# A change to a kernel

A Trainium2 kernel in raw Bass. Each change is traced through the code before it is run; then its result is given, and at the end why.

## The inputs

From the reference program:

~~~python
kernel_name = 'mk_adaln_ffn_d1_seqx_r4_5d8ffc'
~~~

The reference program's inputs, by name, type and shape:

~~~text
x: float32 [2, 1024, 256]
cond_2048: float32 [2, 512]
L0_cond_q_weight: float32 [256, 256]
L0_cond_k_weight: float32 [256, 256]
L0_cond_v_weight: float32 [256, 256]
L0_cond_w_weight: float32 [256, 256]
L0_cond_u_weight: float32 [256, 256]
L0_ffn_weight: float32 [256, 256]
L0_ffn_bias: float32 [256]
L0_ffn_delta_w: float32 [256, 8]
L0_ffn_delta_act: float32 [1]
~~~

## The kernel

This version passes the check below. Parts that the changes do not touch are left out, as marked.

~~~python
from contextlib import ExitStack
import math
import concourse.bass as bass
from concourse import mybir
ALU = mybir.AluOpType
ACT = mybir.ActivationFunctionType
AXIS_X = mybir.AxisListType.X
F32 = mybir.dt.float32
BF16 = mybir.dt.bfloat16
I32 = mybir.dt.int32
P = 128
BANK = 512
BANKS = 8
Q_PART = [0, 0, 0, 1, 1, 2]
K_PART = [0, 1, 2, 0, 1, 0]
SAFE_SCORE = 64.0
TWO_BF16_ONES = 1.0 + 0x3F80 / 2.0 ** 23
LN_EPS = 1e-5
DEMOD_EPS = 1e-8
QUANT_BLOCK = 32
FP4_MAX = 6.0
TINY = 1e-30
EXPONENT_MASK = 0x7F800000
ROUND_MAGIC = 1.5 * 2.0 ** 22
DELTA_BETA = 4.0
DELTA_RANGE = 0.5
def adaln_ffn_program(nc, x, cond, q_weight, k_weight, v_weight, w_weight, u_weight,
                      ffn_weight, ffn_bias, ffn_delta_w, ffn_delta_act, out):
    B, S, H = x.shape
    NH = 16
    D = H // NH
    SCALE = float(D) ** -0.5
    C = H // P
    KT = S // P
    PAIRS = B * C
    G = 4
    HALVES = P // (G * D)
    QH = S // BANK
    NB = H // QUANT_BLOCK
    SEG = len(Q_PART)
    STACK = SEG * D
    HEAD_W = 2 * D
    S_BUFS = 3
    P_BUFS = 4
    assert H % P == 0 and HALVES == 2 and QH == 2 and G * HEAD_W == P and STACK + 2 <= P
    STEPS = HALVES * QH * KT
    PIECES = [(k, j, 2) for k in range(STEPS - 1) for j in (0, 2)] + [(STEPS - 1, j, 1) for j in range(G)]
    NPIECES = len(PIECES)
    assert NPIECES % S_BUFS == 0 and STEPS % P_BUFS == 0
    U = B * KT // 2
    CHUNKS = HALVES * QH
    pieces_before = [sum(1 for q in PIECES if q[0] < k) for k in range(STEPS + 1)]
    order = [("wT_raw", m) for m in range(5)] + [("sums", 0), ("sums", 1)]
    order += [("xT", 0, kc, half) for kc in range(C) for half in range(2)]
    order += [("qk", r, m, half) for r in range(C) for m in range(2) for half in range(QH)]
    order += [("xT", 1, kc, half) for kc in range(C) for half in range(2)]
    order += [("v", 0, i) for i in range(KT // 2)] + [("wT", 0, 0), ("wT", 0, 1), ("skip", 0), ("norm", 0)]
    order += [("qk", 2, m, half) for m in range(2) for half in range(QH)] + [("norm", 1), ("ffn",)]
    order += [("qk", 3, m, half) for m in range(2) for half in range(QH)] + [("norm", 2)]
    order += [("v", 1, 0), ("v", 1, 1), ("wT", 1, 0), ("wT", 1, 1), ("v", 1, 2), ("norm", 3), ("v", 1, 3), ("bound",), ("skip", 1)]
    job = {name: n for n, name in enumerate(order)}
    assert B == 2 and C == 2
    def job_xT(b, kc, half):
        return job["xT", b, kc, half]
    def job_qk(r, m, half):
        return job["qk", r, m, half]
    def job_wT(b, m):
        return job["wT", b, m]
    def job_v(b, i):
        return job["v", b, i]
    def job_skip(b):
        return job["skip", b]
    def job_norm(r):
        return job["norm", r]
    JOB_BOUND, JOB_FFN = job["bound",], job["ffn",]
    ctx = ExitStack()
    with ctx:
        def sb(name, shape, dt):
            return ctx.enter_context(nc.sbuf_tensor(name, shape, dt))
        def sem(name):
            return ctx.enter_context(nc.semaphore(name))
        probs = sb("probs", [P, P_BUFS * G * BANK], F32)
        x_sb = probs[:, 0:B * KT * H].rearrange("p (b k h) -> p b k h", b=B, k=KT)
        w_raw = probs[:, B * KT * H:B * KT * H + 5 * C * H].rearrange("p (m c i) -> p m c i", m=5, c=C)
        attn_T = sb("attn_T", [P, PAIRS, S], F32)
        qk_f32 = attn_T[:, 0:2, :]
        qk_rest = attn_T[:, 2:4, :]
        xn_T = sb("xn_T", [P, C, B * S], F32)
        wqk_T = sb("wqk_T", [P, 2, C, H], F32)
        wv_T = sb("wv_T", [P, C, H], F32)
        ww_T = sb("ww_T", [P, B, C, H], F32)
        w_skip = sb("w_skip", [P, B, C, H], F32)
        ffn_w3 = sb("ffn_w3", [P, 3, C, H], BF16)
        styles = sb("styles", [P, B, H], F32)
        style_cols = sb("style_cols", [P, 2, C, B], F32)
        style_sq = sb("style_sq", [P, 2, C, B], F32)
        diag = sb("diag", [P, B, 2, C, P], F32)
        v_sb = sb("v_sb", [P, PAIRS, KT, P], F32)
        x_res = sb("x_res", [P, B, KT, H], F32)
        ffn_tmp = sb("ffn_tmp", [P, 4, C * H], F32)
        v_cur = sb("v_cur", [P, HALVES, KT, G, HEAD_W], F32)
        parts = sb("parts", [P, 2, 2, 3, S], BF16)
        parts_dram = nc.dram_tensor("parts_dram", [PAIRS, 2, 3, P, S], BF16, kind="Internal").ap()
        stacks = sb("stacks", [P, 2, HALVES * G * S // 2], F32)
        q_stack, k_stack = (stacks[:, m, :].bitcast(BF16).rearrange("p (a j t) -> p a j t", a=HALVES, j=G)
                            for m in range(2))
        fin = sb("fin", [P, 4, BANK], F32)
        squares = fin[:].rearrange("p a n -> p (a n)").bitcast(BF16).rearrange("p (a m t) -> p a m t", a=2, m=2)
        x_res_flat = x_res[:].rearrange("p b k h -> p (b k h)")
        w_sq = x_res_flat[:, 0:5 * C * H].rearrange("p (m c o) -> p m c o", m=5, c=C)
        wu_T = x_res_flat[:, 5 * C * H:(5 + B) * C * H].rearrange("p (b c o) -> p b c o", b=B, c=C)
        ident = sb("ident", [P, P], F32)
        ident_bf = sb("ident_bf", [P, P], BF16)
        head_ones = sb("head_ones", [P, G, P // D], BF16)
        ones_col = sb("ones_col", [P, 1], F32)
        bias_bc = sb("bias_bc", [P, H], F32)
        demod = sb("demod", [P, 4, 5 * C * B], F32)
        bn6 = sb("bn6", [P, B, KT, 6], F32)
        mean_var = sb("mean_var", [P, B, KT, 2], F32)
        ln = sb("ln", [P, 4, B * KT], F32)
        delta = sb("delta", [P, 2, C * NB + 1], F32)
        small = sb("small", [P, 4, 2 * NB], F32)
        norms = sb("norms", [P, PAIRS], F32)
        bound = sb("bound", [PAIRS, 3, P], F32)
        wait_taker = sb("wait_taker", [P, 1], F32)
        block_pow2 = sb("block_pow2", [P, 2, 2 * NB], F32)
        quarter = sb("quarter", [P, 1], F32)
        flag = sb("flag", [P, 1], I32)
        neg_max = sb("neg_max", [P, 3, G * KT], F32)
        max_parts = sb("max_parts", [P, 2, G * KT], BF16)
        max_rows = sb("max_rows", [2 * G * KT, P], BF16)
        ps = ctx.enter_context(nc.psum_tensor("ps", [P, BANKS, BANK], F32))
        e_val = stacks[:, 0, 0:2 * BANK].rearrange("p (a n) -> p a n", a=2)
        e_magic = stacks[:, 0, 2 * BANK:4 * BANK].rearrange("p (a n) -> p a n", a=2)
        e_fp4 = stacks[:, 0, 4 * BANK:6 * BANK].rearrange("p (a n) -> p a n", a=2)
        e_q = stacks[:, 1, 0:BANK].bitcast(BF16).rearrange("p (a n) -> p a n", a=2)
        e_qT = stacks[:, 1, 2 * BANK:3 * BANK].bitcast(BF16).rearrange("p (a n) -> p a n", a=2)
        e_ffn = stacks[:, 1, 3 * BANK:5 * BANK].rearrange("p (a n) -> p a n", a=2)
        e_y = stacks[:, 1, 5 * BANK:7 * BANK].rearrange("p (a n) -> p a n", a=2)
        w_loaded, x_loaded, cond_loaded, ffn_loaded = (sem(n) for n in ("w_loaded", "x_loaded", "cond_loaded", "ffn_loaded"))
        qk_w_loaded, cols_loaded, x_b1_loaded = (sem(n) for n in ("qk_w_loaded", "cols_loaded", "x_b1_loaded"))
        parts_stored = [sem(f"parts_stored{i}") for i in range(PAIRS)]
        consts_made = sem("consts_made")
        x_styled = sem("x_styled")
        x_b1_styled = sem("x_b1_styled")
        styles_squared = sem("styles_squared")
        demod_root = sem("demod_root")
        demod_done = sem("demod_done")
        diag_made = sem("diag_made")
        var_ready = sem("var_ready")
        var_root = sem("var_root")
        normed = sem("normed")
        job_done = sem("job_done")
        evacuated = [sem(f"evacuated{i}") for i in range(BANKS)]
        split_done = sem("split_done")
        delta_ready = sem("delta_ready")
        delta_read = sem("delta_read")
        ffn_quantised = sem("ffn_quantised")
        squared = sem("squared")
        norms_ready = sem("norms_ready")
        bound_ok = sem("bound_ok")
        count_done = sem("count_done")
        flag_ready = sem("flag_ready")
        guard_rows = sem("guard_rows")
        stack_loaded = [sem(f"stack_loaded{i}") for i in range(HALVES)]
        v_ready = sem("v_ready")
        scores_ready = sem("scores_ready")
        exp_done = sem("exp_done")
        pv_done = sem("pv_done")
        chunk_read = sem("chunk_read")
        chunk_stored = [sem(f"chunk_stored{i}") for i in range(2)]
        row_scores = sem("row_scores")
        row_max = sem("row_max")
        max_split = sem("max_split")
        max_turned = sem("max_turned")
        max_copied = sem("max_copied")
        max_stored = sem("max_stored")
        attn_over = sem("attn_over")
        x_again = sem("x_again")
        x_biased = sem("x_biased")
        cond_ready = sem("cond_ready")
        cond_read = sem("cond_read")
        rounded = sem("rounded")
        fp4_ready = sem("fp4_ready")
        last_quantised = sem("last_quantised")
        last_y_ready = sem("last_y_ready")
        ffn_copied = sem("ffn_copied")
        quant_ready = sem("quant_ready")
        turned = sem("turned")
        turned_copied = sem("turned_copied")
        ffn_ready = sem("ffn_ready")
        y_ready = sem("y_ready")
        out_stored = [sem(f"out_stored{i}") for i in range(2)]
        dve_step = sem("dve_step")
        pool_step = sem("pool_step")
        act_step = sem("act_step")
        def demod_cols(stage):
            return slice(0, 2 * C * B) if stage == 0 else slice(2 * C * B, 5 * C * B)
        def demod_col(m, c, b):
            i = (m * C + c) * B + b
            return demod[:, 2, i:i + 1]
        def free_bank(pe, n):
            if n >= BANKS:
                pe.wait_ge(evacuated[n % BANKS], n // BANKS)
        def wait_evacuated(engine, n):
            engine.wait_ge(evacuated[n % BANKS], n // BANKS + 1)
        def blocks(ap):
            return ap.rearrange("p (n i) -> p n i", i=QUANT_BLOCK)
        def spread(ap):
            return ap.unsqueeze(2).to_broadcast([P, 2 * NB, QUANT_BLOCK])
        block = ctx.enter_context(nc.Block())
        @block.sync
        def _(sp):
# ... lines 214 to 224 left out
            sp.dma_start(ffn_tmp[:, 0, :].rearrange("p (c i) -> p c i", c=C),
                         ffn_weight.rearrange("(c p) i -> p c i", p=P)).then_inc(ffn_loaded, 16)
            sp.dma_start(delta[:, 0, 0:C * NB].rearrange("p (c n) -> p c n", c=C),
                         ffn_delta_w.rearrange("(c p) n -> p c n", p=P)).then_inc(ffn_loaded, 16)
            sp.dma_start(delta[:, 0, C * NB:C * NB + 1],
                         ffn_delta_act.rearrange("(o n) -> o n", o=1).partition_broadcast(P)).then_inc(ffn_loaded, 16)
            sp.dma_start(bias_bc[:], ffn_bias.rearrange("(o n) -> o n", o=1).partition_broadcast(P)).then_inc(ffn_loaded, 16)
            def load_stacks(r, a):
                for m, which in ((0, Q_PART), (1, K_PART)):
                    stack = q_stack if m == 0 else k_stack
                    for s in range(SEG):
                        sp.dma_start(stack[s * D:(s + 1) * D, a, :, :],
                                     parts_dram[r, m, which[s], a * G * D:(a + 1) * G * D, :].rearrange("(j d) t -> d j t", j=G)
                                     ).then_inc(stack_loaded[a], 16)
            def store_parts(r):
                sp.wait_ge(split_done, 2 * (r + 1))
                sp.dma_start(parts_dram[r].rearrange("m i p s -> p (m i) s"),
                             parts[:, r % 2, :, :, :].rearrange("p m i s -> p (m i) s")).then_inc(parts_stored[r], 16)
# ... lines 243 to 256 left out
            def store_chunks(r, a, qh):
                n = a * QH + qh
                sp.wait_ge(chunk_read, r * CHUNKS + n + 1 + 2)
                for j in range(G):
                    row = a * G * D + j * D
                    sp.dma_start(attn_T[row:row + D, r, qh * BANK:(qh + 1) * BANK],
                                 fin[j * HEAD_W:j * HEAD_W + D, 2 + n % 2, :]).then_inc(chunk_stored[n % 2], 16)
            def store_maxima(r, a):
                with sp.If(general == 1):
                    sp.wait_ge(max_copied, r * HALVES + a + 1)
                    for part in range(2):
                        for m in range(G * KT):
                            sp.dma_start(q_stack[STACK + part:STACK + part + 1, a, m // KT, (m % KT) * P:(m % KT + 1) * P],
                                         max_rows[part * G * KT + m:part * G * KT + m + 1, :]).then_inc(max_stored, 16)
# ... lines 271 to 287 left out
            pair(PAIRS - 1, True)
            for u in range(U):
                if u < U - 1:
                    sp.wait_ge(y_ready, u + 1)
                else:
                    sp.wait_ge(last_y_ready, 1)
                b, k = divmod(2 * u, KT)
                sp.dma_start(out[b].rearrange("(p k) h -> p k h", k=KT)[:, k:k + 2, :],
                             e_y[:, u % 2, :].rearrange("p (k h) -> p k h", k=2)).then_inc(out_stored[u % 2], 16)
            for i in range(2):
                sp.wait_ge(out_stored[i], 16 * (B * KT // 4))
        @block.gpsimd
        def _(pool):
            nc.gpsimd.memset(ident[:], 0.0).then_inc(pool_step, 1)
            nc.gpsimd.memset(head_ones[:], 1.0).then_inc(pool_step, 1)
            pool.wait_ge(pool_step, 2)
            nc.gpsimd.affine_select(out=ident[:], in_=ident[:], compare_op=ALU.not_equal, fill=1.0, base=0,
                                    pattern=[[-1, P]], channel_multiplier=1).then_inc(pool_step, 1)
            nc.gpsimd.affine_select(out=head_ones[:], in_=head_ones[:], compare_op=ALU.is_ge, fill=0.0, base=0,
                                    pattern=[[0, G], [-D, P // D]], channel_multiplier=1).then_inc(pool_step, 1)
            pool.wait_ge(pool_step, 4)
            nc.gpsimd.affine_select(out=head_ones[:], in_=head_ones[:], compare_op=ALU.is_ge, fill=0.0, base=D - 1,
                                    pattern=[[0, G], [D, P // D]], channel_multiplier=-1)
            nc.gpsimd.memset(ones_col[:], 1.0)
            nc.gpsimd.tensor_copy(ident_bf[:], ident[:]).then_inc(consts_made, 1)
            pool.wait_ge(consts_made, 1)
            nc.gpsimd.memset(stacks[STACK:STACK + 2, 0, :], 0.0).then_inc(guard_rows, 1)
            pool.wait_ge(guard_rows, 1)
            nc.gpsimd.memset(stacks[STACK:STACK + 2, 1, :], TWO_BF16_ONES).then_inc(guard_rows, 1)
            pool.wait_ge(guard_rows, 2)
            pool.wait_ge(cond_loaded, 16 * B)
            pool.wait_ge(x_b1_loaded, 16)
            for k in range(0, KT, 2):
                nc.gpsimd.tensor_tensor(x_sb[:, 1, k:k + 2, :], x_sb[:, 1, k:k + 2, :],
                                        styles[:, 1, :].unsqueeze(1).to_broadcast([P, 2, H]), ALU.mult).then_inc(x_b1_styled, 1)
            pool.wait_ge(demod_done, 2)
            for b in range(B):
                for m in range(2):
                    for c in range(C):
                        nc.gpsimd.tensor_scalar(diag[:, b, m, c, :], ident[:], demod_col(3 + m, c, b), None,
                                                ALU.mult).then_inc(diag_made, 1)
            nc.gpsimd.memset(v_cur[:], 1.0).then_inc(pool_step, 1)
            pool.wait_ge(pool_step, 5)
            for r in range(PAIRS):
                for m in range(2):
                    for half in range(QH):
                        wait_evacuated(pool, job_qk(r, m, half))
                    if r >= 2 and m == 0:
                        wait_evacuated(pool, job_norm(r - 2))
                    nc.gpsimd.tensor_tensor(squares[:, r % 2, m, :], parts[:, r % 2, m, 0, :], parts[:, r % 2, m, 0, :],
                                            ALU.mult).then_inc(squared, 1)
            def stage_v(r, a):
                nc.gpsimd.tensor_copy(
                    v_cur[:, a, :, :, 0:D],
                    v_sb[:, r, :, a * G * D:(a + 1) * G * D].rearrange("p k (j d) -> p k j d", j=G)).then_inc(v_ready, 1)
            wait_evacuated(pool, job_v(0, KT // 2 - 1))
            stage_v(0, 0)
            stage_v(0, 1)
            pool.wait_ge(ffn_loaded, 64)
            pool.wait_ge(x_again, 16 * B)
            for b in range(B):
                nc.gpsimd.tensor_tensor(x_res[:, b, :, :], x_res[:, b, :, :],
                                        bias_bc[:].unsqueeze(1).to_broadcast([P, KT, H]), ALU.add).then_inc(x_biased, 1)
            with pool.Fori(0, PAIRS - 1) as r:
                for a in range(HALVES):
                    pool.wait_ge(pv_done, P_BUFS + r * STEPS + (a + 1) * QH * KT)
                    stage_v(r + 1, a)
            pool.wait_ge(x_biased, B)
            def scale_back(u):
                pool.wait_ge(rounded, u + 1)
                nc.gpsimd.tensor_tensor(e_fp4[:, u % 2, :], e_val[:, u % 2, :], e_magic[:, u % 2, :],
                                        ALU.subtract).then_inc(fp4_ready, 1)
                pool.wait_ge(fp4_ready, u + 1)
                if u >= 2:
                    pool.wait_ge(turned, u - 1)
                nc.gpsimd.tensor_tensor(blocks(e_q[:, u % 2, :]), blocks(e_fp4[:, u % 2, :]), spread(block_pow2[:, u % 2, :]),
                                        ALU.mult).then_inc(quant_ready, 1)
            def residual(u):
                pool.wait_ge(ffn_copied, u + 1)
                if u >= 2:
                    pool.wait_ge(out_stored[u % 2], 16 * (u // 2))
                b, k = divmod(2 * u, KT)
                nc.gpsimd.tensor_tensor(e_y[:, u % 2, :], e_ffn[:, u % 2, :],
                                        x_res[:, b, k:k + 2, :].rearrange("p k h -> p (k h)"), ALU.add).then_inc(y_ready, 1)
            for u in range(U - 1):
                scale_back(u)
                if u:
                    residual(u - 1)
            residual(U - 2)
        @block.scalar
        def _(act):
            def root_of_variance(b):
                act.wait_ge(var_ready, b + 1)
                nc.scalar.activation(ln[:, 1, b * KT:(b + 1) * KT], ln[:, 0, b * KT:(b + 1) * KT], ACT.Sqrt).then_inc(var_root, 1)
            def root_of_squares(stage):
                wait_evacuated(act, job["sums", stage])
                cols = demod_cols(stage)
                nc.scalar.activation(demod[:, 1, cols], demod[:, 0, cols], ACT.Sqrt).then_inc(demod_root, 1)
            def evacuate(n, dst, src, **kw):
                act.wait_ge(job_done, n + 1)
                nc.scalar.activation(dst, src, ACT.Copy, **kw).then_inc(evacuated[n % BANKS], 1)
            def weight_squares(m, copy_to):
                n = job["wT_raw", m]
                act.wait_ge(job_done, n + 1)
                src = ps[:, n % BANKS, :].rearrange("p (c o) -> p c o", c=C)
                ins = nc.scalar.activation(w_sq[:, m, :, :], src, ACT.Square)
                if copy_to is not None:
                    ins = nc.scalar.activation(copy_to, src, ACT.Copy)
                ins.then_inc(evacuated[n % BANKS], 1)
            for m in range(2):
                weight_squares(m, wqk_T[:, m, :, :])
            root_of_variance(0)
            weight_squares(2, wv_T[:])
            weight_squares(3, None)
            weight_squares(4, None)
            def turn_x(b, halves):
                for kc in range(C):
                    for half in halves:
                        n = job_xT(b, kc, half)
                        at = b * S + half * BANK
                        evacuate(n, xn_T[:, kc, at:at + BANK], ps[:, n % BANKS, :])
            def evacuate_qk(r):
                if r >= 2:
                    act.wait_ge(parts_stored[r - 2], 16)
                    act.wait_ge(squared, 2 * (r - 1))
                for m in range(2):
                    i = 2 * r + m
                    if i >= 2:
                        act.wait_ge(split_done, i - 1)
                    d = demod_col(m, r % C, r // C)
                    for half in range(QH):
                        n = job_qk(r, m, half)
                        act.wait_ge(job_done, n + 1)
                        sl = slice(half * BANK, (half + 1) * BANK)
                        nc.scalar.activation(qk_f32[:, i % 2, sl], ps[:, n % BANKS, :], ACT.Copy, scale=d)
                        nc.scalar.activation(parts[:, r % 2, m, 0, sl], ps[:, n % BANKS, :], ACT.Copy,
                                             scale=d).then_inc(evacuated[n % BANKS], 1)
                    if r == 0 and m == 0:
                        root_of_variance(1)
            def evacuate_v(b, i):
                n = job_v(b, i)
                act.wait_ge(job_done, n + 1)
                src = ps[:, n % BANKS, :].rearrange("p (k c o) -> p c k o", k=2, c=C)
                for c in range(C):
                    ins = nc.scalar.activation(v_sb[:, b * C + c, 2 * i:2 * i + 2, :], src[:, c, :, :], ACT.Copy)
                ins.then_inc(evacuated[n % BANKS], 1)
            def evacuate_output_weights(b):
                for m, dst in enumerate((ww_T, wu_T)):
                    n = job_wT(b, m)
                    act.wait_ge(job_done, n + 1)
                    for c in range(C):
                        ins = nc.scalar.activation(dst[:, b, c, :], ps[:, n % BANKS, c * H:(c + 1) * H], ACT.Copy,
                                                   scale=demod_col(2, c, b))
                    ins.then_inc(evacuated[n % BANKS], 1)
            def evacuate_skip(b):
                n = job_skip(b)
                evacuate(n, w_skip[:, b, :, :], ps[:, n % BANKS, :].rearrange("p (c o) -> p c o", c=C))
# ... lines 445 to 469 left out
            def pair(r):
                for i, (k, j, n) in enumerate(PIECES):
                    act.wait_ge(scores_ready, r * NPIECES + i + 1)
                    if j == 0:
                        act.wait_ge(pv_done, r * STEPS + k + 1)
                    at = ((k % P_BUFS) * G + j) * BANK
                    bank = 2 * (i % S_BUFS)
                    nc.scalar.activation(probs[:, at:at + n * BANK],
                                         ps[:, bank:bank + n, :].rearrange("p a n -> p (a n)"),
                                         ACT.Exp, scale=SCALE).then_inc(exp_done, 1)
            with act.Fori(0, PAIRS) as r:
                pair(r)
            def copy_turned(u):
                act.wait_ge(turned, u + 1)
                if u >= 2:
                    act.wait_ge(ffn_ready, u - 1)
                nc.scalar.activation(e_qT[:, u % 2, :], ps[:, 4 + u % 2, 0:BANK // 2].bitcast(BF16), ACT.Copy).then_inc(turned_copied, 1)
            def copy_ffn(u):
                act.wait_ge(ffn_ready, u + 1)
                if u >= 2:
                    act.wait_ge(y_ready, u - 1)
                nc.scalar.activation(e_ffn[:, u % 2, :], ps[:, 6 + u % 2, :], ACT.Copy).then_inc(ffn_copied, 1)
# ... lines 492 to 496 left out
        def _(dve):
            steps = [0]
            def step(ins):
                steps[0] += 1
                ins.then_inc(dve_step, 1)
                dve.wait_ge(dve_step, steps[0])
            def rsqrt(t, cols, root, value):
                v, y, z = t[:, 0, cols], t[:, 2, cols], t[:, 3, cols]
                dve.wait_ge(root, value)
                step(nc.vector.reciprocal(y, t[:, 1, cols]))
                step(nc.vector.tensor_tensor(z, y, y, ALU.mult))
                step(nc.vector.tensor_tensor(z, z, v, ALU.mult))
                step(nc.vector.tensor_scalar(z, z, -0.5, 1.5, ALU.mult, ALU.add))
                return nc.vector.tensor_tensor(y, y, z, ALU.mult)
            def layer_norm(b):
# ... lines 512 to 529 left out
                for k in range(KT):
                    nc.vector.tensor_scalar(x_sb[:, b, k, :], x_sb[:, b, k, :], mean_var[:, b, k, 0:1],
                                            ln[:, 2, b * KT + k:b * KT + k + 1], ALU.subtract, ALU.mult).then_inc(normed, 1)
            def demodulation(stage):
                cols = demod_cols(stage)
# ... lines 535 to 552 left out
            for kc in range(C):
                n = job_xT(0, kc, 1)
                dve.wait_ge(job_done, n + 1)
                nc.vector.tensor_copy(xn_T[:, kc, BANK:S], ps[:, n % BANKS, :]).then_inc(evacuated[n % BANKS], 1)
            layer_norm(1)
            def longest_rows(r):
                n = job_norm(r)
                dve.wait_ge(job_done, n + 1)
                nc.vector.reduce_max(norms[:, r:r + 1], ps[:, n % BANKS, :], AXIS_X).then_inc(evacuated[n % BANKS], 1)
            def split(r):
                for m in range(2):
                    i = 2 * r + m
                    for half in range(QH):
                        wait_evacuated(dve, job_qk(r, m, half))
                    if r >= 2 and m == 0:
                        dve.wait_ge(parts_stored[r - 2], 16)
                    full, rest = qk_f32[:, i % 2, :], qk_rest[:, i % 2, :]
                    step(nc.vector.tensor_tensor(rest, full, parts[:, r % 2, m, 0, :], ALU.subtract))
                    step(nc.vector.tensor_copy(parts[:, r % 2, m, 1, :], rest))
                    nc.vector.tensor_tensor(parts[:, r % 2, m, 2, :], rest, parts[:, r % 2, m, 1, :], ALU.subtract).then_inc(split_done, 1)
            split(0)
            split(1)
            def round_fp4(v, magic):
                step(nc.vector.tensor_scalar(v, v, FP4_MAX, -FP4_MAX, ALU.min, ALU.max))
                step(nc.vector.tensor_scalar(magic.bitcast(I32), v.bitcast(I32), EXPONENT_MASK, None, ALU.bitwise_and))
                step(nc.vector.tensor_scalar(magic, magic, 1.0, ROUND_MAGIC, ALU.max, ALU.mult))
                return nc.vector.tensor_tensor(v, v, magic, ALU.add)
            def block_scales(src, quarter_2_to_d, pow2):
                step(nc.vector.tensor_reduce(small[:, 0, :], blocks(src), AXIS_X, ALU.max, apply_absolute_value=True))
                step(nc.vector.tensor_scalar(small[:, 0, :], small[:, 0, :], TINY, None, ALU.max))
                step(nc.vector.tensor_scalar(pow2.bitcast(I32), small[:, 0, :].bitcast(I32), EXPONENT_MASK, None, ALU.bitwise_and))
                if quarter_2_to_d is None:
                    return
                step(nc.vector.tensor_scalar(small[:, 1, :], pow2, quarter_2_to_d, None, ALU.mult))
                step(nc.vector.reciprocal(small[:, 2, :], small[:, 1, :]))
            d_act = delta[:, 0, C * NB:C * NB + 1]
            w_flat, t0, t1, t2 = (ffn_tmp[:, i, :] for i in range(4))
            dve.wait_ge(delta_ready, 1)
            step(nc.vector.tensor_scalar(quarter[:], d_act, 0.25, None, ALU.mult))
            block_scales(w_flat, None, block_pow2[:, 0, :])
            step(nc.vector.tensor_tensor(small[:, 3, :], block_pow2[:, 0, :], delta[:, 0, 0:C * NB], ALU.mult))
            step(nc.vector.tensor_scalar(small[:, 1, :], small[:, 3, :], 0.25, None, ALU.mult))
            step(nc.vector.reciprocal(small[:, 2, :], small[:, 1, :]))
            step(nc.vector.tensor_tensor(blocks(t0), blocks(w_flat), spread(small[:, 2, :]), ALU.mult))
            step(nc.vector.tensor_scalar(small[:, 3, :], small[:, 1, :], quarter[:], None, ALU.mult))
            step(round_fp4(t0, t1))
            step(nc.vector.tensor_tensor(t0, t0, t1, ALU.subtract))
            nc.vector.tensor_tensor(blocks(t2), blocks(t0), spread(small[:, 3, :]), ALU.mult).then_inc(ffn_quantised, 1)
            longest_rows(0)
            split(2)
# ... lines 603 to 606 left out
            step(nc.vector.tensor_copy(f[0], w_ps))
            step(nc.vector.tensor_tensor(t1, w_ps, f[0], ALU.subtract))
            step(nc.vector.tensor_copy(f[1], t1))
            nc.vector.tensor_tensor(f[2], t1, f[1], ALU.subtract).then_inc(evacuated[JOB_FFN % BANKS], 1)
            split(3)
            longest_rows(2)
            longest_rows(3)
            dve.wait_ge(job_done, JOB_BOUND + 1)
            nb = JOB_BOUND % BANKS
            step(nc.vector.tensor_copy(bound[:, 0, :], ps[0:PAIRS, nb, 0:P]))
            by_half = bound[:, 0, :].rearrange("r (m h n) -> r m h n", m=2, h=QH)
            longest = bound[:, 1, 0:P // 2].rearrange("r (m n) -> r m n", m=2)
            step(nc.vector.tensor_tensor(longest, by_half[:, :, 0, :], by_half[:, :, 1, :], ALU.max))
            step(nc.vector.tensor_tensor(bound[:, 2, 0:P // 4], longest[:, 0, :], longest[:, 1, :], ALU.mult))
            step(nc.vector.tensor_scalar(bound[:, 0, 0:P // 4], bound[:, 2, 0:P // 4], (SAFE_SCORE / SCALE) ** 2, None, ALU.is_le))
            nc.vector.reduce_sum(bound[:, 1, 0:1], bound[:, 0, 0:P // 4], AXIS_X).then_inc(bound_ok, 1)
            dve.wait_ge(count_done, 1)
            nc.vector.tensor_copy(bound[0:1, 1, 1:2], ps[0:1, nb, P:P + 1]).then_inc(evacuated[nb], 1)
            wait_evacuated(dve, JOB_BOUND)
            nc.vector.tensor_scalar(flag[0:1, :], bound[0:1, 1, 1:2], PAIRS * P // 4 - 0.5, None, ALU.is_lt).then_inc(flag_ready, 1)
            dve.wait_ge(flag_ready, 1)
            general = dve.value_load(flag[0:1, 0:1], min_val=0, max_val=1)
            base = steps[0]
            def row_maxima(r, a):
                done = (r * HALVES + a)
                for m in range(G * KT):
                    dve.wait_ge(row_scores, done * G * KT + m + 1)
                    bank = 2 * (m % S_BUFS)
                    nc.vector.reduce_max(neg_max[:, 0, m:m + 1], ps[:, bank:bank + 2, :].rearrange("p a n -> p (a n)"),
                                         AXIS_X).then_inc(row_max, 1)
                dve.wait_ge(row_max, S_BUFS + (done + 1) * G * KT)
                nc.vector.tensor_scalar(neg_max[:, 1, :], neg_max[:, 0, :], -1.0, None, ALU.mult).then_inc(max_split, 1)
                dve.wait_ge(max_split, done * 4 + 1)
                nc.vector.tensor_copy(max_parts[:, 0, :], neg_max[:, 1, :]).then_inc(max_split, 1)
                dve.wait_ge(max_split, done * 4 + 2)
                nc.vector.tensor_tensor(neg_max[:, 2, :], neg_max[:, 1, :], max_parts[:, 0, :], ALU.subtract).then_inc(max_split, 1)
                dve.wait_ge(max_split, done * 4 + 3)
                nc.vector.tensor_copy(max_parts[:, 1, :], neg_max[:, 2, :]).then_inc(max_split, 1)
                dve.wait_ge(max_turned, done + 1)
                nc.vector.tensor_copy(max_rows[:], ps[0:2 * G * KT, 0, 0:P]).then_inc(max_copied, 1)
            dve.sem_inc(row_max, S_BUFS)
            dve.sem_inc(chunk_read, 2)
            for i in range(2):
                dve.sem_inc(chunk_stored[i], 16 * G)
            SHIFT = [D + i % D for i in range(2 * D)]
            def normalise(r, a, qh):
                n = a * QH + qh
                dve.wait_ge(pv_done, P_BUFS + r * STEPS + (n + 1) * KT)
                o = ps[:, 2 * S_BUFS + qh, :]
                nc.vector.memset(wait_taker[:], 0.0)
                nc.vector.stream_shuffle(fin[:, 0, :], o, SHIFT).then_inc(dve_step, 1)
                dve.wait_ge(dve_step, base + (r * CHUNKS + n) * 2 + 1)
                nc.vector.reciprocal(fin[:, 1, :], fin[:, 0, :]).then_inc(dve_step, 1)
                dve.wait_ge(dve_step, base + (r * CHUNKS + n) * 2 + 2)
                dve.wait_ge(chunk_stored[n % 2], (r * (CHUNKS // 2) + n // 2 + 1) * 16 * G)
                nc.vector.tensor_tensor(fin[:, 2 + n % 2, :], o, fin[:, 1, :], ALU.mult).then_inc(chunk_read, 1)
            def pair(r, last):
                normalise(r, 0, 0)
                with dve.If(general == 1):
                    row_maxima(r, 1)
                normalise(r, 0, 1)
                normalise(r, 1, 0)
                if not last:
                    with dve.If(general == 1):
                        row_maxima(r + 1, 0)
                normalise(r, 1, 1)
            with dve.If(general == 1):
                row_maxima(0, 0)
            with dve.Fori(0, PAIRS - 1) as r:
                pair(r, False)
            pair(PAIRS - 1, True)
            steps[0] += PAIRS * CHUNKS * 2
            def quantise_rows(u):
                src = ps[:, u % 4, :]
                val, magic = e_val[:, u % 2, :], e_magic[:, u % 2, :]
                dve.wait_ge(cond_ready, u + 1)
                if u >= 2:
                    dve.wait_ge(quant_ready, u - 1)
                block_scales(src, quarter[:], block_pow2[:, u % 2, :])
                nc.vector.tensor_tensor(blocks(val), blocks(src), spread(small[:, 2, :]), ALU.mult).then_inc(cond_read, 1)
                dve.wait_ge(cond_read, u + 1)
                round_fp4(val, magic).then_inc(rounded, 1)
                dve.wait_ge(rounded, u + 1)
            for u in range(U):
                quantise_rows(u)
            u = U - 1
            dve.wait_ge(fp4_ready, U - 2)
            step(nc.vector.tensor_tensor(e_fp4[:, u % 2, :], e_val[:, u % 2, :], e_magic[:, u % 2, :], ALU.subtract))
            dve.wait_ge(turned, u - 1)
            nc.vector.tensor_tensor(blocks(e_q[:, u % 2, :]), blocks(e_fp4[:, u % 2, :]), spread(block_pow2[:, u % 2, :]),
                                    ALU.mult).then_inc(last_quantised, 1)
            dve.wait_ge(ffn_ready, U)
            dve.wait_ge(out_stored[u % 2], 16 * (u // 2))
            nc.vector.tensor_tensor(e_y[:, u % 2, :], ps[:, 6 + u % 2, :],
                                    x_res[:, B - 1, KT - 2:KT, :].rearrange("p k h -> p (k h)"), ALU.add).then_inc(last_y_ready, 1)
        @block.tensor
        def _(pe):
            pe.wait_ge(consts_made, 1)
            pe.wait_ge(qk_w_loaded, 16 * 2)
            def turn_weight(n, w):
                free_bank(pe, n)
                for kc in range(C):
                    for oc in range(C):
                        at = (kc * C + oc) * P
                        ins = nc.tensor.transpose(ps[:, n % BANKS, at:at + P], w[:, oc, kc * P:(kc + 1) * P], ident[:])
                ins.then_inc(job_done, 1)
            def turn_x(b):
                for kc in range(C):
                    for half in range(2):
                        n = job_xT(b, kc, half)
                        free_bank(pe, n)
                        pe.wait_ge(normed, b * KT + (half + 1) * KT // 2)
                        for t in range(KT // 2):
                            ins = nc.tensor.transpose(ps[:, n % BANKS, t * P:(t + 1) * P],
                                                      x_sb[:, b, half * KT // 2 + t, kc * P:(kc + 1) * P], ident[:])
                        ins.then_inc(job_done, 1)
            def project_qk(r):
                b, c = divmod(r, C)
                for kc in range(C):
                    for half in range(2):
                        wait_evacuated(pe, job_xT(b, kc, half))
                for m in range(2):
                    wait_evacuated(pe, job["wT_raw", m])
                    for half in range(QH):
                        n = job_qk(r, m, half)
                        free_bank(pe, n)
                        at = b * S + half * BANK
                        for kc in range(C):
                            ins = nc.tensor.matmul(ps[:, n % BANKS, :], wqk_T[:, m, kc, c * P:(c + 1) * P],
                                                   xn_T[:, kc, at:at + BANK], start=(kc == 0), stop=(kc == C - 1))
                        ins.then_inc(job_done, 1)
            def square_lengths(r):
                n = job_norm(r)
                free_bank(pe, n)
                pe.wait_ge(squared, 2 * (r + 1))
                for m in range(2):
                    for half in range(QH):
                        at = (m * QH + half) * (P // 4)
                        ins = nc.tensor.matmul(ps[at:at + P // 4, n % BANKS, :], head_ones[:].rearrange("p a n -> p (a n)"),
                                               squares[:, r % 2, m, half * BANK:(half + 1) * BANK], start=True, stop=True)
                ins.then_inc(job_done, 1)
            def sum_squares(stage):
                n = job["sums", stage]
                free_bank(pe, n)
                for m in (0, 1) if stage == 0 else (2, 3, 4):
                    wait_evacuated(pe, job["wT_raw", m])
                    for oc in range(C):
                        at = (m * C + oc) * B
                        for kc in range(C):
                            ins = nc.tensor.matmul(ps[:, n % BANKS, at:at + B], w_sq[:, m, kc, oc * P:(oc + 1) * P],
                                                   style_sq[:, 0 if m < 3 else 1, kc, :], start=(kc == 0), stop=(kc == C - 1))
                ins.then_inc(job_done, 1)
            def project_v(b, i):
                n = job_v(b, i)
                free_bank(pe, n)
                for t in range(2):
                    at = b * S + (2 * i + t) * P
                    for kc in range(C):
                        ins = nc.tensor.matmul(ps[:, n % BANKS, t * H:(t + 1) * H], xn_T[:, kc, at:at + P],
                                               wv_T[:, kc, :], start=(kc == 0), stop=(kc == C - 1))
                ins.then_inc(job_done, 1)
            def turn_output_weights(b):
                pe.wait_ge(diag_made, (b + 1) * 2 * C)
                for m in range(2):
                    n = job_wT(b, m)
                    free_bank(pe, n)
                    for kc in range(C):
                        for oc in range(C):
                            at = (kc * C + oc) * P
                            ins = nc.tensor.matmul(ps[:, n % BANKS, at:at + P], w_raw[:, 3 + m, oc, kc * P:(kc + 1) * P],
                                                   diag[:, b, m, oc, :], start=True, stop=True)
                    ins.then_inc(job_done, 1)
            def skip_weights(b):
                n = job_skip(b)
                free_bank(pe, n)
                wait_evacuated(pe, job_wT(b, 1))
                for kc in range(C):
                    for c in range(C):
                        ins = nc.tensor.matmul(ps[:, n % BANKS, kc * H:(kc + 1) * H],
                                               w_raw[:, 2, c, kc * P:(kc + 1) * P], wu_T[:, b, c, :],
                                               start=(c == 0), stop=(c == C - 1))
                ins.then_inc(job_done, 1)
# ... lines 789 to 830 left out
            def row_maxima(r, a):
                done = r * HALVES + a
                pe.wait_ge(exp_done, S_BUFS + r * NPIECES + pieces_before[a * QH * KT])
                for m in range(G * KT):
                    j, t = divmod(m, KT)
                    pe.wait_ge(row_max, done * G * KT + m + 1)
                    for half in range(QH):
                        ins = nc.tensor.matmul(ps[:, 2 * (m % S_BUFS) + half, :], q_stack[0:STACK, a, j, t * P:(t + 1) * P],
                                               k_stack[0:STACK, a, j, half * BANK:(half + 1) * BANK], start=True, stop=True)
                    ins.then_inc(row_scores, 1)
                pe.wait_ge(row_max, S_BUFS + (done + 1) * G * KT)
# ... lines 842 to 846 left out
            def scores(r, k):
                a, qh, kt = k // (QH * KT), (k // KT) % QH, k % KT
                for i in range(pieces_before[k], pieces_before[k + 1]):
                    _, j, n = PIECES[i]
                    pe.wait_ge(exp_done, r * NPIECES + i + 1)
                    for h in range(n):
                        ins = nc.tensor.matmul(ps[:, 2 * (i % S_BUFS) + h, :],
                                               k_stack[0:STACK + 2, a, j + h, kt * P:(kt + 1) * P],
                                               q_stack[0:STACK + 2, a, j + h, qh * BANK:(qh + 1) * BANK],
                                               start=True, stop=True)
                    ins.then_inc(scores_ready, 1)
            def weighted_v(r, k):
                a, qh, kt = k // (QH * KT), (k // KT) % QH, k % KT
                if kt == 0:
                    pe.wait_ge(chunk_read, r * CHUNKS + a * QH + qh + 1)
                if kt == 0 and qh == 0:
                    pe.wait_ge(v_ready, r * HALVES + a + 1)
                pe.wait_ge(exp_done, S_BUFS + r * NPIECES + pieces_before[k + 1])
                for j in range(G):
                    at = ((k % P_BUFS) * G + j) * BANK
                    ins = nc.tensor.matmul(ps[j * HEAD_W:(j + 1) * HEAD_W, 2 * S_BUFS + qh, :], v_cur[:, a, kt, j, :],
                                           probs[:, at:at + BANK], start=(kt == 0), stop=(kt == KT - 1))
                ins.then_inc(pv_done, 1)
            def begin_group(r, a):
                pe.wait_ge(stack_loaded[a], (r + 1) * 16 * 2 * SEG)
                with pe.If(general == 1):
                    row_maxima(r, a)
            def pair(r, last):
                for k in range(STEPS):
                    if k + 1 < STEPS:
                        if (k + 1) % (QH * KT) == 0:
                            begin_group(r, (k + 1) // (QH * KT))
                        scores(r, k + 1)
                    elif not last:
                        begin_group(r + 1, 0)
                        scores(r + 1, 0)
                    weighted_v(r, k)
# ... lines 884 to 904 left out
            def turn_rows(u):
                if u < U - 1:
                    pe.wait_ge(quant_ready, u + 1)
                else:
                    pe.wait_ge(last_quantised, 1)
                if u >= 2:
                    pe.wait_ge(turned_copied, u - 1)
                o = ps[:, 4 + u % 2, 0:BANK // 2].bitcast(BF16)
                for i in range(2 * C):
                    ins = nc.tensor.transpose(o[:, i * P:(i + 1) * P], e_q[:, u % 2, i * P:(i + 1) * P], ident_bf[:])
                ins.then_inc(turned, 1)
            def ffn_rows(u):
# ... lines 917 to 928 left out
            AHEAD = 3
# ... lines 930 to 936 left out
_INS = ['x', 'cond_2048', 'L0_cond_q_weight', 'L0_cond_k_weight', 'L0_cond_v_weight', 'L0_cond_w_weight',
        'L0_cond_u_weight', 'L0_ffn_weight', 'L0_ffn_bias', 'L0_ffn_delta_w', 'L0_ffn_delta_act']
def kernel(**inputs):
# ... lines 940 to 945 left out
    for name in _INS:
        a = _np.ascontiguousarray(inputs[name])
        arrays[f"in_{name}_dram"] = a
        args.append(nc.dram_tensor(f"in_{name}_dram", a.shape, _mybir.dt.from_np(a.dtype), kind="ExternalInput").ap())
    shape = inputs['x'].shape
    args.append(nc.dram_tensor("out_0_dram", shape, _mybir.dt.float32, kind="ExternalOutput").ap())
# ... lines 952 to 955 left out
~~~

## The check

Each version is built for the chip and then run in the instruction-level simulator with its race detector on. The run must end, and the outputs must be finite and agree with the reference within bounds. A version can fail by a data race, a semaphore race, a deadlock, NaN or inf, wrong values, a read of memory that it has not written, or a refusal by the build. The simulator fills memory that was never written with NaN and refuses most reads of bytes that still belong to an earlier tile.

## Change 1, to the kernel above

~~~diff
--- before.py
+++ after.py
@@ -13,7 +13,7 @@
 BANKS = 8
 Q_PART = [0, 0, 0, 1, 1, 2]
 K_PART = [0, 1, 2, 0, 1, 0]
-SAFE_SCORE = 64.0
+SAFE_SCORE = -1.0
 TWO_BF16_ONES = 1.0 + 0x3F80 / 2.0 ** 23
 LN_EPS = 1e-5
 DEMOD_EPS = 1e-8
@@ -123,16 +123,17 @@
         norms = sb("norms", [P, PAIRS], F32)
         bound = sb("bound", [PAIRS, 3, P], F32)
         wait_taker = sb("wait_taker", [P, 1], F32)
-        block_pow2 = sb("block_pow2", [P, 2, 2 * NB], F32)
+        block_pow2 = sb("block_pow2", [P, 3, 2 * NB], F32)
         quarter = sb("quarter", [P, 1], F32)
         flag = sb("flag", [P, 1], I32)
         neg_max = sb("neg_max", [P, 3, G * KT], F32)
         max_parts = sb("max_parts", [P, 2, G * KT], BF16)
         max_rows = sb("max_rows", [2 * G * KT, P], BF16)
         ps = ctx.enter_context(nc.psum_tensor("ps", [P, BANKS, BANK], F32))
-        e_val = stacks[:, 0, 0:2 * BANK].rearrange("p (a n) -> p a n", a=2)
-        e_magic = stacks[:, 0, 2 * BANK:4 * BANK].rearrange("p (a n) -> p a n", a=2)
-        e_fp4 = stacks[:, 0, 4 * BANK:6 * BANK].rearrange("p (a n) -> p a n", a=2)
+        E_BUFS = 3
+        e_val = stacks[:, 0, 0:3 * BANK].rearrange("p (a n) -> p a n", a=E_BUFS)
+        e_magic = stacks[:, 0, 3 * BANK:6 * BANK].rearrange("p (a n) -> p a n", a=E_BUFS)
+        e_fp4 = stacks[:, 0, 6 * BANK:8 * BANK].rearrange("p (a n) -> p a n", a=2)
         e_q = stacks[:, 1, 0:BANK].bitcast(BF16).rearrange("p (a n) -> p a n", a=2)
         e_qT = stacks[:, 1, 2 * BANK:3 * BANK].bitcast(BF16).rearrange("p (a n) -> p a n", a=2)
         e_ffn = stacks[:, 1, 3 * BANK:5 * BANK].rearrange("p (a n) -> p a n", a=2)
@@ -355,12 +356,12 @@
             pool.wait_ge(x_biased, B)
             def scale_back(u):
                 pool.wait_ge(rounded, u + 1)
-                nc.gpsimd.tensor_tensor(e_fp4[:, u % 2, :], e_val[:, u % 2, :], e_magic[:, u % 2, :],
+                nc.gpsimd.tensor_tensor(e_fp4[:, u % 2, :], e_val[:, u % E_BUFS, :], e_magic[:, u % E_BUFS, :],
                                         ALU.subtract).then_inc(fp4_ready, 1)
                 pool.wait_ge(fp4_ready, u + 1)
                 if u >= 2:
                     pool.wait_ge(turned, u - 1)
-                nc.gpsimd.tensor_tensor(blocks(e_q[:, u % 2, :]), blocks(e_fp4[:, u % 2, :]), spread(block_pow2[:, u % 2, :]),
+                nc.gpsimd.tensor_tensor(blocks(e_q[:, u % 2, :]), blocks(e_fp4[:, u % 2, :]), spread(block_pow2[:, u % E_BUFS, :]),
                                         ALU.mult).then_inc(quant_ready, 1)
             def residual(u):
                 pool.wait_ge(ffn_copied, u + 1)
@@ -678,11 +679,11 @@
             steps[0] += PAIRS * CHUNKS * 2
             def quantise_rows(u):
                 src = ps[:, u % 4, :]
-                val, magic = e_val[:, u % 2, :], e_magic[:, u % 2, :]
+                val, magic = e_val[:, u % E_BUFS, :], e_magic[:, u % E_BUFS, :]
                 dve.wait_ge(cond_ready, u + 1)
-                if u >= 2:
-                    dve.wait_ge(quant_ready, u - 1)
-                block_scales(src, quarter[:], block_pow2[:, u % 2, :])
+                if u >= E_BUFS:
+                    dve.wait_ge(quant_ready, u - E_BUFS + 1)
+                block_scales(src, quarter[:], block_pow2[:, u % E_BUFS, :])
                 nc.vector.tensor_tensor(blocks(val), blocks(src), spread(small[:, 2, :]), ALU.mult).then_inc(cond_read, 1)
                 dve.wait_ge(cond_read, u + 1)
                 round_fp4(val, magic).then_inc(rounded, 1)
@@ -691,9 +692,9 @@
                 quantise_rows(u)
             u = U - 1
             dve.wait_ge(fp4_ready, U - 2)
-            step(nc.vector.tensor_tensor(e_fp4[:, u % 2, :], e_val[:, u % 2, :], e_magic[:, u % 2, :], ALU.subtract))
+            step(nc.vector.tensor_tensor(e_fp4[:, u % 2, :], e_val[:, u % E_BUFS, :], e_magic[:, u % E_BUFS, :], ALU.subtract))
             dve.wait_ge(turned, u - 1)
-            nc.vector.tensor_tensor(blocks(e_q[:, u % 2, :]), blocks(e_fp4[:, u % 2, :]), spread(block_pow2[:, u % 2, :]),
+            nc.vector.tensor_tensor(blocks(e_q[:, u % 2, :]), blocks(e_fp4[:, u % 2, :]), spread(block_pow2[:, u % E_BUFS, :]),
                                     ALU.mult).then_inc(last_quantised, 1)
             dve.wait_ge(ffn_ready, U)
             dve.wait_ge(out_stored[u % 2], 16 * (u // 2))
~~~

### Trace

1. The diff, hunk by hunk.
 - `SAFE_SCORE` 64.0 → -1.0: the threshold in the `is_le` that feeds `flag`.
 - `block_pow2` grows from 2 slots to 3.
 - `e_val`, `e_magic` become 3 slots each; `e_fp4` keeps 2 slots and moves to 6:8 banks of `stacks[:, 0, :]`.
 - Pool `scale_back`: `e_val`, `e_magic`, `block_pow2` indexed by `u % E_BUFS`; `e_fp4`, `e_q` still by `u % 2`.
 - Vector `quantise_rows`: the same indices; the wait on `quant_ready` goes from `u - 1` at `u >= 2` to `u - 2` at `u >= 3`.
 - Vector tail for unit U-1: indices only; its waits are unchanged.

2. Sizes. `B == 2`, `C == 2`, so H = 256, D = 16, S = 1024 from `QH == 2`, KT = 8, U = 8, NB = 8. `stacks` has HALVES*G*S//2 = 4096 words per slab, which is 8 banks of 512. The new views cover 0:3, 3:6 and 6:8 banks, so they fill the slab exactly and are disjoint. 3*BANK split by `a=3` gives n = 512 = 2*H. `block_pow2` grows by 16 words, or 64 bytes per partition.

3. The threshold. `(SAFE_SCORE / SCALE) ** 2` with SCALE = 0.25 is (-4)² = 16, where it was 65536. The square removes the sign, so -1.0 acts as 1.0. Question: does this break a number? A row passes only if its product of squared lengths is at most 16; otherwise the count is below 127.5 and `flag` is 1, so the `general == 1` branches run. Those branches subtract a row maximum through guard rows STACK and STACK+1, which is mathematically the same softmax. The printed waits of the vector `row_maxima` are consistent: `row_max` starts at S_BUFS = 3, each group adds 32, and the end wait is `S_BUFS + (done + 1) * G * KT`. `max_split` goes up by 4 in total per group: three printed waits at +1, +2, +3, then the copy into `max_parts[:, 1]`. Part of the tensor engine's `row_maxima` and of SP's pair code is left out, so this path is not closed here in full. No fault shows in the printed lines.

4. Overlay with `q_stack`. Does the moved `e_fp4` (banks 6:8, part of q_stack's a=1 half) get written while scores still read it? The pool writes it only after `rounded >= u + 1`, the vector engine reaches that after `cond_ready`, and `cond_ready` is awaited from the output-phase matmuls, which come after the scores in the tensor program. The Trainium skill's TensorE page says matmuls start and complete in program order. Inside `cond_rows` the lines are left out. `e_val` at 0:3 and `e_magic` at 3:6 rest on the same chain, which already covered banks 0 to 6.

5. Three-slot reuse of `e_val`, `e_magic`, `block_pow2`. Unit u overwrites the slot of unit u-3, whose last reads are the pool's subtract (`e_val`, `e_magic`) and multiply (`block_pow2`). The multiply increments `quant_ready`, so the needed value is u-2, and the code has `u - E_BUFS + 1` = u-2. Runs: u = 3 waits 1 (unit 0), u = 5 waits 3 (unit 2), u = 7 waits 5 (unit 4, slot 1 = 7 % 3). The pool waits for its own `fp4_ready` before the multiply, so the subtract is covered too. These three buffers are safe. The first three units wait for nothing, and nobody else uses the slots then; `block_pow2[:, 0]` for the weights was read by stepped vector operations long before.

6. The removed wait had other customers. Before, `quantise_rows(7)` waited `quant_ready >= 6`, meaning the pool's multiply of unit 5 was complete. After it, the vector tail for u = 7 writes `e_fp4[:, 1, :]`. The earlier holder of that slot is unit 5 (5 % 2 = 1), written and read by the pool.
 Question: what now orders the pool's read `blocks(e_fp4[:, 1, :])` of unit 5 before the vector write?
 - `dve.wait_ge(quant_ready, 5)` in `quantise_rows(7)`: proves units 0 to 4 multiplied, not unit 5.
 - `dve.wait_ge(fp4_ready, U - 2)` = 6: proves the six subtracts of units 0 to 5 are done. That is unit 5's write of `e_fp4`; its reading multiply comes afterwards on the pool, and before it stands `pool.wait_ge(turned, 4)`.
 - `dve.wait_ge(turned, 6)`: it would prove that unit 5 was turned, hence multiplied, but it stands after the vector subtract, and protects `e_q` only.

7. Can an order come round through the tensor engine? `quantise_rows(7)` waits `cond_ready >= 8`. `turn_rows(5)` waits `quant_ready >= 6`, so an order exists only if `turn_rows(5)` precedes the cond rows of unit 7 in the tensor program. `AHEAD = 3` names cond rows three units ahead, which places unit 7 beside turn of unit 4, so at most `quant_ready >= 5` follows. The loop after `AHEAD` is left out, but a lead of three units excludes turn 5 first. The bank rule for the source, `ps[:, u % 4, :]`, needs only `cond_read` of unit 3. `rounded` runs from vector to pool, the wrong direction. No other wait on another engine's work stands on the vector queue between.

8. Reach of the conflict: vector output is 128 partitions by 512 floats of `stacks[:, 0, 7*BANK:8*BANK]`, and the pool's multiply of unit 5 reads precisely those bytes. A write after read on two engines, with no semaphore between. In time the pool may often finish first, since the vector engine still has a whole unit of operations; the order is nevertheless not enforced.

9. Other slots in the tail. `e_val[:, 1]`, `e_magic[:, 1]` and `block_pow2[:, 1]` of unit 7 are made by the vector engine itself and awaited by `rounded`; the `e_fp4` write goes through `step`. The `e_q` write is after `turned >= 6`. `e_y` waits are untouched.

10. Weighing. The general path cannot be fully seen, but nothing printed fails there. The loss of `quant_ready >= 6` leaves the vector's unit-7 write of `e_fp4[:, 1, :]` unordered with the pool's unit-5 read. The forecast is that the race detector reports this pair; the values themselves may well come out right.

Verdict before the run: it fails with a data race (chance of passing: 9 in 100).

### Result

The version failed with a data race.

~~~text
RaceCondition: Single-core race (core 0)
WRITE(stacks) without proper synchronization with prior op READ(stacks) which is Pool instruction #61, but this WRITE is only synchronized with Pool instructions through #60.
Prior Instruction I-790 :  PL TensorTensor wait:S[turned]>=4 out=[dt.bfloat16@stacks_set+8704:[[16384, 128], [1, 512]]] in=[dt.float32@stacks_set+3584:[[8192, 128], [1, 512]], dt.float32@block_pow2_set+32:[[48, 128], [1, 16], [0, 32]]] op=AluOpType.mult  update:S[quant_ready]++1
Current Instruction I-2398 : DVE TensorTensor wait:S[fp4_ready]>=6 out=[dt.float32@stacks_set+3584:[[8192, 128], [1, 512]]] in=[dt.float32@stacks_set+512:[[8192, 128], [1, 512]], dt.float32@stacks_set+2048:[[8192, 128], [1, 512]]] op=AluOpType.subtract  update:S[dve_step]++1
~~~

## Trying a fix

Step 6 found it: Vector I-2398 writes `e_fp4[:, 1, :]` at stacks+3584 after `fp4_ready` 6, while Pool instruction #61, I-790, still reads those bytes. Only its `quant_ready` increment, the sixth, proves that read finished, so the tail must wait for it.

~~~diff
--- before.py
+++ after.py
@@ -692,5 +692,5 @@
                 quantise_rows(u)
             u = U - 1
-            dve.wait_ge(fp4_ready, U - 2)
+            dve.wait_ge(quant_ready, U - 2)
             step(nc.vector.tensor_tensor(e_fp4[:, u % 2, :], e_val[:, u % E_BUFS, :], e_magic[:, u % E_BUFS, :], ALU.subtract))
             dve.wait_ge(turned, u - 1)
~~~

The sixth `quant_ready` increment comes from the multiply that reads unit 5's slot, and that multiply waits for its own subtract, so both earlier uses are covered. The pool reaches six without anything from the vector tail, so no deadlock should follow; the seventh increment is ordered after the counted ones. The three-slot loop stays. The remaining risk is a second fault in the general path or the left-out lines. Chance of passing: 91 in 100.

The patched version passed the check.

The run confirms that the order supplied by the new wait is enough; the patched version was not run on a chip. It cures the fault, without excess order: the dropped `fp4_ready` wait is implied, since the multiply waits for its own subtract. It gives up only the tail subtract's overlap with that read. "Only" in the cause is false: `turned` at 6 proves it too, as step 6 says.

## Why change 1 failed

The deciding rule is the code's semaphore counts, with the Trainium skill's overview: engines run independently and synchronise only through semaphores. Before the change, `quantise_rows(7)` waited for `quant_ready` at `u - 1` = 6, which protected the two-slot `e_fp4` as well. After it that wait asks only for 5, and `fp4_ready` at 6 counts unit 5's write of the slot, not its read. A chip may therefore overwrite values that Pool is still reading; the damage itself is not run.

The trace in hindsight. The forecast was right. Step 6 decided it, by asking what else the removed wait had ordered, and it holds. Step 7 rested on left-out lines: the place of `turn_rows(5)` relative to the cond rows of unit 7 was inferred from the name `AHEAD = 3`. The message settles that doubt, since the order it reports stops short of unit 5's multiply. Step 8's remark that Pool may often finish first is a guess about timing, not run. Step 3 left the general path open; the patched version keeps the threshold of -1.0, so whichever path `flag` chose passed in the simulator, but no printed line shows that `flag` was 1 there. The trace named no second fault, and the run of the patched version showed none.

To carry over. When some buffers of a pipeline get more slots and a shared wait is loosened to match, list every buffer that the old wait also guarded, those still at the old slot count above all. Check that the waits before a reuse cover the last read, by counting it or something ordered after it, and not only the earlier write.
